# First raw Bass version of the fused LoRA gated MLP plus per-sequence channel mix, with split float32r matmuls and hand-written semaphores

A Trainium2 kernel in raw Bass, reviewed for correctness before it was run.

## The reference

~~~python
import numpy as np
import jax
import jax.numpy as jnp
def _softmax(x, axis=-1):
    return jax.nn.softmax(x, axis=axis)
def _gelu(x):
    return jax.nn.gelu(x, approximate=True)
def _silu(x):
    return jax.nn.silu(x)
def _sigmoid(x):
    return jax.nn.sigmoid(x)
def _layernorm(x, axis=-1, eps=1e-05):
    m = jnp.mean(x, axis=axis, keepdims=True)
    v = jnp.var(x, axis=axis, keepdims=True)
    return (x - m) / jnp.sqrt(v + eps)
def _scatter_add(tgt, idx, src, axis=0):
    return tgt.at[idx].add(src)
def _segment_sum(src, seg, n):
    return jax.ops.segment_sum(src, seg, n)
kernel_name = 'mk_cond_resid_d2_seqx_r8_4ebedf'
def setup_inputs(seed: int=0):
    np.random.seed(seed)
    _w = jnp.asarray
    def _rec_inputs():
        import jax
        import jax.numpy as jnp
        _rk = jax.random.key(seed)
        x = 7.22e-05 + 1 * jax.random.normal(jax.random.fold_in(_rk, 1), (64, 32, 512), jnp.float32)
        _lenS = 32 - jax.random.randint(jax.random.fold_in(_rk, 7), (64,), 0, max(1, 32 // 4) + 1, jnp.int32)
        _lenS2 = 32 - jax.random.randint(jax.random.fold_in(_rk, 8), (64,), 0, max(1, 32 // 4) + 1, jnp.int32)
        itok_B_2_6 = jax.random.randint(jax.random.fold_in(_rk, 11), (64,), 2, 7, jnp.int32)
        itok_B_0_15 = jax.random.randint(jax.random.fold_in(_rk, 12), (64,), 0, 16, jnp.int32)
        return (x, itok_B_2_6, itok_B_0_15)
    x, itok_B_2_6, itok_B_0_15 = _rec_inputs()
    def _L0_cond_setup():
        import jax, jax.numpy as jnp
        import numpy as np
        B, N, H, F = (4, 64, 512, 1376)
        L, R, RANK = (1, 16, 16)
        SCALE = 0.5
        key = jax.random.key(seed)
        ks = jax.random.split(key, 12)
        nrm = lambda k, shape, fan: jax.random.normal(k, shape, jnp.float32) * fan ** (-0.5)
        inp = {'x': jax.random.normal(ks[0], (B, N, H), jnp.float32), 'W_gate': nrm(ks[1], (F, H), H), 'W_up': nrm(ks[2], (F, H), H), 'W_down': nrm(ks[3], (H, F), F), 'A_gate': nrm(ks[4], (L, R, RANK, H), H), 'B_gate': nrm(ks[5], (L, R, F, RANK), RANK), 'A_up': nrm(ks[6], (L, R, RANK, H), H), 'B_up': nrm(ks[7], (L, R, F, RANK), RANK), 'A_down': nrm(ks[8], (L, R, RANK, F), F), 'B_down': nrm(ks[9], (L, R, H, RANK), RANK), 'lora_indices': jax.random.randint(ks[10], (B,), 0, R), 'layer_idx': 0}
        return inp
    _L0_cond_all = _L0_cond_setup()
    _L0_cond_in = {k: v for k, v in _L0_cond_all.items() if k in ('W_gate', 'W_up', 'W_down', 'A_gate', 'B_gate', 'A_up', 'B_up', 'A_down', 'B_down')}
    del _L0_cond_all
    def _L1_cond_setup():
        import jax, jax.numpy as jnp
        import numpy as np
        B, C, T = (64, 32, 512)
        S, D = (16, 32)
        key = jax.random.key(seed)
        k1, k2, k3 = jax.random.split(key, 3)
        x = jax.random.normal(k1, (B, C, T), dtype=jnp.float32)
        condition = jax.random.randint(k2, (B,), 0, S, dtype=jnp.int64)
        bound = float(np.sqrt(6.0 / C))
        weights = jax.random.uniform(k3, (S, C, D), dtype=jnp.float32, minval=-bound, maxval=bound)
        return {'x': x, 'condition': condition, 'weights': weights}
    _L1_cond_all = _L1_cond_setup()
    _L1_cond_in = {k: v for k, v in _L1_cond_all.items() if k in ('weights',)}
    del _L1_cond_all
    return {'x': x, 'itok_B_2_6': itok_B_2_6, 'itok_B_0_15': itok_B_0_15, 'L0_cond_W_gate': _L0_cond_in['W_gate'], 'L0_cond_W_up': _L0_cond_in['W_up'], 'L0_cond_W_down': _L0_cond_in['W_down'], 'L0_cond_A_gate': _L0_cond_in['A_gate'], 'L0_cond_B_gate': _L0_cond_in['B_gate'], 'L0_cond_A_up': _L0_cond_in['A_up'], 'L0_cond_B_up': _L0_cond_in['B_up'], 'L0_cond_A_down': _L0_cond_in['A_down'], 'L0_cond_B_down': _L0_cond_in['B_down'], 'L1_cond_weights': _L1_cond_in['weights']}
def reference(x, itok_B_2_6, itok_B_0_15, L0_cond_W_gate, L0_cond_W_up, L0_cond_W_down, L0_cond_A_gate, L0_cond_B_gate, L0_cond_A_up, L0_cond_B_up, L0_cond_A_down, L0_cond_B_down, L1_cond_weights):
    import jax
    import jax.numpy as jnp
    def _L0_cond_ref(x, W_gate, W_up, W_down, A_gate, B_gate, A_up, B_up, A_down, B_down, lora_indices, layer_idx):
        import jax, jax.numpy as jnp
        import numpy as np
        B, N, H, F = (4, 64, 512, 1376)
        L, R, RANK = (1, 16, 16)
        SCALE = 0.5
        def lora_add(base, inp, A, B):
            Ab = A[layer_idx][lora_indices]
            Bb = B[layer_idx][lora_indices]
            t = jnp.einsum('bri,bni->bnr', Ab, inp)
            return base + jnp.einsum('bor,bnr->bno', Bb, t) * SCALE
        gate = lora_add(jnp.einsum('bnh,fh->bnf', x, W_gate), x, A_gate, B_gate)
        up = lora_add(jnp.einsum('bnh,fh->bnf', x, W_up), x, A_up, B_up)
        act = jax.nn.silu(gate) * up
        down = lora_add(jnp.einsum('bnf,hf->bnh', act, W_down), act, A_down, B_down)
        return down
    def _L1_cond_ref(x, condition, weights):
        import jax, jax.numpy as jnp
        import numpy as np
        B, C, T = (64, 32, 512)
        S, D = (16, 32)
        W = weights[condition]
        return jnp.einsum('bct,bcd->bdt', x, W)
    x = x + _L0_cond_ref(x, L0_cond_W_gate, L0_cond_W_up, L0_cond_W_down, L0_cond_A_gate, L0_cond_B_gate, L0_cond_A_up, L0_cond_B_up, L0_cond_A_down, L0_cond_B_down, itok_B_2_6, 0)
    x = x + _L1_cond_ref(x, itok_B_0_15, L1_cond_weights)
    return x
_drawn_inputs = setup_inputs
def setup_inputs(seed=0):
    import zlib
    import numpy as np
    out = dict(_drawn_inputs(seed))
    spreads = {}
    factors = {}
    for name, (base, spread) in spreads.items():
        noise = np.random.default_rng([zlib.crc32(name.encode()), seed]).standard_normal(out[name].shape)
        drawn = base * np.exp(spread * noise) if base else spread * noise
        out[name] = jnp.asarray(drawn.astype(out[name].dtype))
    for name, factor in factors.items():
        out[name] = (out[name] * factor).astype(out[name].dtype)
    return out
~~~

## The kernel

A first version; none has passed the check yet.

The kernel runs the whole two-layer residual block in one launch, sixteen tiles of four sequences each, with the MLP weights held in SBUF. Each matmul operand of the MLP is split into a float32r high part and a float32r remainder, and three products of the parts stand in for an fp32 product. Adapter and mixing rows are gathered by indirect DMA one tile ahead. The low-rank down step, residual and channel mix of a tile are carried into the next tile, so that the tensor engine stays busy, with semaphores ordering all five engines.

~~~python
from contextlib import ExitStack
import concourse.bass as bass
from concourse import mybir
F32 = mybir.dt.float32
F32R = mybir.dt.float32r
I32 = mybir.dt.int32
ALU = mybir.AluOpType
ACT = mybir.ActivationFunctionType
P = 128
SEQS, CH, H = 64, 32, 512
F = 1376
ADAPTERS, RANK = 16, 16
LORA_SCALE = 0.5
TILE_SEQS = P // CH
TILES = SEQS // TILE_SEQS
KH = H // P
RR = TILE_SEQS * RANK
SECTIONS = [(0, 512), (512, 512), (1024, F - 1024)]
NS = len(SECTIONS)
CHUNKS = [(c * P, min(P, F - c * P)) for c in range(-(-F // P))]
NC = len(CHUNKS)
A_GU = KH * 2 * RANK
A_ROW = A_GU + NC * RANK
B_ROW = 2 * F + H
WD = H + RR
HALF = WD // 2
PIECE = 1024
SLOTS = 3
def weight_pieces():
    pieces = []
    for c0, n in SECTIONS:
        for m in ("gate", "up"):
            for half in range(2):
                pieces.append((m, KH * c0 + half * 2 * n, 2 * n))
    for c in range(0, NC, 2):
        if c + 1 < NC and CHUNKS[c + 1][1] == P:
            pieces.append(("down", c, 2))
        else:
            pieces += [("down", i, 1) for i in range(c, min(c + 2, NC))]
    return pieces
PIECES = weight_pieces()
SECTION_PIECES = [4 * (s + 1) for s in range(NS)]
def section_of(chunk):
    return min(chunk // 4, NS - 1)
def build(nc, x, xT, w_gate, w_up, w_down, a_rows, b_rows, mix_rows, which, mult, lane, out):
    with ExitStack() as ctx:
        def sb(name, shape, dt=F32):
            return ctx.enter_context(nc.sbuf_tensor(name, shape, dt))
        def bank(name):
            return ctx.enter_context(nc.psum_tensor(name, [P, 512], F32))
        def sem(name):
            return ctx.enter_context(nc.semaphore(name))
        w_hi = {m: sb(f"w_{m}_hi", [P, KH * F], F32R) for m in ("gate", "up")}
        w_lo = {m: sb(f"w_{m}_lo", [P, KH * F], F32R) for m in ("gate", "up")}
        wd_hi = sb("wd_hi", [P, NC, WD], F32R)
        wd_lo = sb("wd_lo", [P, NC, WD], F32R)
        landing = sb("landing", [P, SLOTS, PIECE])
        a_raw = sb("a_raw", [P, TILE_SEQS, A_ROW])
        a_gu = sb("a_gu", [P, KH, 2, 2 * RR], F32R)
        b_raw = sb("b_raw", [RR, B_ROW])
        b_gu = sb("b_gu", [P, 2 * F], F32R)
        b_dn = sb("b_dn", [P, H], F32R)
        xT_raw = sb("xT_raw", [P, KH * P])
        xT_hi = sb("xT_hi", [P, KH * P], F32R)
        xT_lo = sb("xT_lo", [P, KH * P], F32R)
        x_sb = sb("x_sb", [P, H])
        out_sb = sb("out_sb", [P, H])
        t_mid = sb("t_mid", [P, 2 * RR])
        t_sum = sb("t_sum", [P, 2 * RR])
        t_gu = sb("t_gu", [P, 2, 2 * RR])
        t_dn = sb("t_dn", [P, 2 * RR])
        tT_hi = sb("tT_hi", [P, 2, P], F32R)
        tT_lo = sb("tT_lo", [P, 2, P], F32R)
        tdT_hi = sb("tdT_hi", [P, P], F32R)
        tdT_lo = sb("tdT_lo", [P, P], F32R)
        act = [sb(f"act{i}", [P, 512]) for i in range(2)]
        actT_hi = sb("actT_hi", [P, NC, P], F32R)
        actT_lo = sb("actT_lo", [P, NC, P], F32R)
        mix_raw = sb("mix_raw", [P, CH])
        mix_w = sb("mix_w", [P, P])
        ident = sb("ident", [P, P])
        mask = sb("mask", [P, RR])
        which_sb = sb("which_sb", [P, TILES, TILE_SEQS + 2], I32)
        mult_sb = sb("mult_sb", [P, TILE_SEQS + 2], I32)
        lane_sb = sb("lane_sb", [P, TILE_SEQS + 2], I32)
        scaled = sb("scaled", [P, TILES, TILE_SEQS + 2], I32)
        rows = sb("rows", [P, TILES, TILE_SEQS + 2], I32)
        waited = sb("waited", [1, 1], I32)
        rows_now = sb("rows_now", [P, TILE_SEQS + 1], I32)
        mix_rows_now = sb("mix_rows_now", [P, 1], I32)
        ps_gate = [bank(f"ps_gate{i}") for i in range(2)]
        ps_up = [bank(f"ps_up{i}") for i in range(2)]
        ps_down = [bank(f"ps_down{i}") for i in range(2)]
        ps_turn = bank("ps_turn")
        ps_misc = bank("ps_misc")
        w_landed = [sem(f"w_landed{i}") for i in range(SLOTS)]
        which_landed = sem("which_landed")
        xT_landed = sem("xT_landed")
        x_landed = sem("x_landed")
        a_landed = sem("a_landed")
        b_landed = sem("b_landed")
        mix_landed = sem("mix_landed")
        stored = sem("stored")
        ident_zeroed = sem("ident_zeroed")
        ident_ready = sem("ident_ready")
        mask_zeroed = sem("mask_zeroed")
        mask_ready = sem("mask_ready")
        scaled_ready = sem("scaled_ready")
        rows_ready = sem("rows_ready")
        rows_copied = sem("rows_copied")
        mix_rows_copied = sem("mix_rows_copied")
        w_hi_ready = sem("w_hi_ready")
        xT_hi_ready = sem("xT_hi_ready")
        a_gu_hi_ready = sem("a_gu_hi_ready")
        b_gu_hi_ready = sem("b_gu_hi_ready")
        a_dn_hi_ready = sem("a_dn_hi_ready")
        b_dn_hi_ready = sem("b_dn_hi_ready")
        t_mid_ready = sem("t_mid_ready")
        tT_hi_ready = sem("tT_hi_ready")
        tdT_hi_ready = sem("tdT_hi_ready")
        silu_ready = sem("silu_ready")
        actT_hi_ready = sem("actT_hi_ready")
        w_ready = sem("w_ready")
        xT_ready = sem("xT_ready")
        a_gu_ready = sem("a_gu_ready")
        b_gu_ready = sem("b_gu_ready")
        a_dn_ready = sem("a_dn_ready")
        b_dn_ready = sem("b_dn_ready")
        t_sum_ready = sem("t_sum_ready")
        t_gu_ready = sem("t_gu_ready")
        tT_ready = sem("tT_ready")
        t_dn_ready = sem("t_dn_ready")
        tdT_ready = sem("tdT_ready")
        act_ready = sem("act_ready")
        actT_ready = sem("actT_ready")
        mix_ready = sem("mix_ready")
        h_ready = sem("h_ready")
        out_ready = sem("out_ready")
        t_done = sem("t_done")
        xT_used = sem("xT_used")
        section_done = sem("section_done")
        t_turned = sem("t_turned")
        td_turned = sem("td_turned")
        act_turned = sem("act_turned")
        down_done = sem("down_done")
        down_lora_done = sem("down_lora_done")
        mix_done = sem("mix_done")
        def w_at(w, s, k):
            c0, n = SECTIONS[s]
            return w[:, KH * c0 + k * n:KH * c0 + (k + 1) * n]
        block = ctx.enter_context(nc.Block())
        @block.sync
        def _(sp):
            def load_xT(t):
                sp.dma_start(xT_raw[:, :], xT[bass.ds(t * P, P), :]).then_inc(xT_landed, 16)
            def load_x(t):
                sp.dma_start(x_sb[:, :], x[bass.ds(t * P, P), :]).then_inc(x_landed, 16)
            def store(t):
                sp.wait_ge(out_ready, t + 1)
                sp.dma_start(out[bass.ds(t * P, P), :], out_sb[:, :]).then_inc(stored, 16)
            sp.dma_start(which_sb[:, :, :], which).then_inc(which_landed, 16)
            sp.dma_start(mult_sb[:, :], mult).then_inc(which_landed, 16)
            sp.dma_start(lane_sb[:, :], lane).then_inc(which_landed, 16)
            load_xT(0)
            for n, (m, at, cols) in enumerate(PIECES):
                if n >= SLOTS:
                    sp.wait_ge(w_ready, n - SLOTS + 1)
                slot = landing[:, n % SLOTS, :]
                if m == "down":
                    k = CHUNKS[at][1]
                    sp.dma_start(slot[0:k, 0:cols * H].rearrange("p (c n) -> p c n", n=H),
                                 w_down[at * P:at * P + cols * k, :].rearrange("(c p) n -> p c n", p=k))\
                      .then_inc(w_landed[n % SLOTS], 16)
                else:
                    src = w_gate if m == "gate" else w_up
                    sp.dma_start(slot[:, 0:cols], src[:, at:at + cols]).then_inc(w_landed[n % SLOTS], 16)
            sp.wait_ge(xT_ready, 1)
            load_xT(1)
            load_x(0)
            with sp.Fori(2, TILES) as t:
                sp.wait_ge(xT_ready, t)
                load_xT(t)
                store(t - 2)
                load_x(t - 1)
            for t in (TILES - 2, TILES - 1):
                store(t)
                if t + 1 < TILES:
                    load_x(t + 1)
            sp.wait_ge(stored, 16 * TILES)
        @block.gpsimd
        def _(pool):
            pool.memset(ident[:, :], 0.0).then_inc(ident_zeroed, 1)
            pool.wait_ge(ident_zeroed, 1)
            pool.affine_select(out=ident[:, :], in_=ident[:, :], compare_op=ALU.not_equal, fill=1.0, base=0,
                               pattern=[[-1, P]], channel_multiplier=1).then_inc(ident_ready, 1)
            pool.wait_ge(rows_ready, 1)
            def indirect_after(semaphore, value):
                pool.wait_ge(semaphore, value)
                pool.tensor_tensor(waited[:, :], lane_sb[0:1, 0:1], lane_sb[0:1, 0:1], ALU.add)
            def gathers(t, first=False):
                if not first:
                    pool.wait_ge(a_dn_ready, t)
                    pool.wait_ge(b_dn_ready, t)
                now = rows[:, bass.ds(t, 1), :].rearrange("p o c -> p (o c)")
                pool.tensor_copy(rows_now[:, :], now[:, 0:TILE_SEQS + 1])\
                    .then_inc(rows_copied, 1)
                indirect_after(rows_copied, t + 1)
                for q in range(TILE_SEQS):
                    pool.indirect_dma_start(
                        a_raw[:, q, :], None, a_rows,
                        bass.IndirectOffsetOnAxis(ap=rows_now[:, q:q + 1], axis=0)).then_inc(a_landed, 16)
                pool.indirect_dma_start(
                    b_raw[:, :], None, b_rows,
                    bass.IndirectOffsetOnAxis(ap=rows_now[0:RR, TILE_SEQS:TILE_SEQS + 1], axis=0))\
                    .then_inc(b_landed, 16)
                if not first:
                    pool.wait_ge(mix_ready, t)
                pool.tensor_copy(mix_rows_now[:, :], now[:, TILE_SEQS + 1:TILE_SEQS + 2]).then_inc(mix_rows_copied, 1)
                indirect_after(mix_rows_copied, t + 1)
                pool.indirect_dma_start(
                    mix_raw[:, :], None, mix_rows,
                    bass.IndirectOffsetOnAxis(ap=mix_rows_now[:, :], axis=0))\
                    .then_inc(mix_landed, 16)
            gathers(0, first=True)
            with pool.Fori(1, TILES) as t:
                gathers(t)
        @block.scalar
        def _(sc):
            def hi(dst, src):
                return nc.scalar.activation(dst, src, ACT.Copy)
            def split_x(t, first=False):
                sc.wait_ge(xT_landed, 16 * (t + 1))
                if not first:
                    sc.wait_ge(xT_used, t)
                hi(xT_hi[:, :], xT_raw[:, :]).then_inc(xT_hi_ready, 1)
            def split_a_gu(t, first=False):
                sc.wait_ge(a_landed, 16 * TILE_SEQS * (t + 1))
                if not first:
                    sc.wait_ge(t_done, t)
                hi(a_gu[:, :, 0, :].rearrange("p k (q c) -> p q k c", q=TILE_SEQS),
                   a_raw[:, :, 0:A_GU].rearrange("p q (k c) -> p q k c", k=KH)).then_inc(a_gu_hi_ready, 1)
            def split_b_gu(t, first=False):
                sc.wait_ge(b_landed, 16 * (t + 1))
                if not first:
                    sc.wait_ge(section_done, NS * t)
                hi(b_gu[0:RR, :], b_raw[:, 0:2 * F]).then_inc(b_gu_hi_ready, 1)
            def split_weights(n0, n1):
                for n in range(n0, n1):
                    m, at, cols = PIECES[n]
                    sc.wait_ge(w_landed[n % SLOTS], 16 * (n // SLOTS + 1))
                    slot = landing[:, n % SLOTS, :]
                    if m == "down":
                        k = CHUNKS[at][1]
                        hi(wd_hi[0:k, at:at + cols, 0:H],
                           slot[0:k, 0:cols * H].rearrange("p (c n) -> p c n", n=H)).then_inc(w_hi_ready, 1)
                    else:
                        hi(w_hi[m][:, at:at + cols], slot[:, 0:cols]).then_inc(w_hi_ready, 1)
            def turn_td(t):
                sc.wait_ge(td_turned, t + 1)
                hi(tdT_hi[:, :], ps_turn[:, 0:P]).then_inc(tdT_hi_ready, 1)
            def silu(t, s):
                n = SECTIONS[s][1]
                sc.wait_ge(section_done, NS * t + s + 1)
                if s == 2:
                    sc.wait_ge(act_turned, NS * t + 1)
                nc.scalar.activation(act[s % 2][:, 0:n], ps_gate[s % 2][:, 0:n], ACT.Silu).then_inc(silu_ready, 1)
            def act_hi(t, s):
                sc.wait_ge(act_turned, NS * t + s + 1)
                for c in range(4 * s, min(4 * s + 4, NC)):
                    if CHUNKS[c][1] < P:
                        continue
                    last = c
                c0, m = 4 * s, last + 1 - 4 * s
                i = hi(actT_hi[:, c0:c0 + m, :], ps_turn[:, 0:m * P].rearrange("p (c n) -> p c n", n=P))
                if s == NS - 1:
                    k = CHUNKS[-1][1]
                    i = hi(actT_hi[0:k, NC - 1, :], ps_turn[0:k, m * P:(m + 1) * P])
                i.then_inc(actT_hi_ready, 1)
            def tile(t, first=False):
                if first:
                    split_x(t, first)
                    split_a_gu(t, first)
                    split_weights(0, SECTION_PIECES[0])
                split_b_gu(t, first)
                if not first:
                    turn_td(t - 1)
                sc.wait_ge(t_done, t + 1)
                hi(t_mid[:, :], ps_misc[:, 2 * RR:4 * RR]).then_inc(t_mid_ready, 1)
                sc.wait_ge(t_turned, t + 1)
                hi(tT_hi[:, :, :], ps_turn[:, 0:2 * P].rearrange("p (g n) -> p g n", g=2)).then_inc(tT_hi_ready, 1)
                if first:
                    split_weights(SECTION_PIECES[0], SECTION_PIECES[1])
                silu(t, 0)
                act_hi(t, 0)
                if first:
                    split_weights(SECTION_PIECES[1], SECTION_PIECES[2])
                hi(wd_hi[:, :, H:WD].rearrange("p c (q r) -> p q c r", q=TILE_SEQS),
                   a_raw[:, :, A_GU:A_ROW].rearrange("p q (c r) -> p q c r", c=NC)).then_inc(a_dn_hi_ready, 1)
                if not first:
                    sc.wait_ge(down_lora_done, t)
                hi(b_dn[0:RR, :], b_raw[:, 2 * F:B_ROW]).then_inc(b_dn_hi_ready, 1)
                silu(t, 1)
                act_hi(t, 1)
                if first:
                    split_weights(SECTION_PIECES[2], len(PIECES))
                silu(t, 2)
                act_hi(t, 2)
            def next_splits(t):
                split_x(t)
                split_a_gu(t)
            tile(0, first=True)
            with sc.Fori(1, TILES) as t:
                next_splits(t)
                tile(t)
            turn_td(TILES - 1)
        @block.vector
        def _(ve):
            def lo(dst, src, hi_part):
                return nc.vector.tensor_tensor(dst, src, hi_part.bitcast(F32), ALU.subtract)
            def split_x(t):
                ve.wait_ge(xT_hi_ready, t + 1)
                lo(xT_lo[:, :], xT_raw[:, :], xT_hi[:, :]).then_inc(xT_ready, 1)
            def split_a_gu(t):
                ve.wait_ge(a_gu_hi_ready, t + 1)
                lo(a_gu[:, :, 1, :].rearrange("p k (q c) -> p q k c", q=TILE_SEQS),
                   a_raw[:, :, 0:A_GU].rearrange("p q (k c) -> p q k c", k=KH),
                   a_gu[:, :, 0, :].rearrange("p k (q c) -> p q k c", q=TILE_SEQS)).then_inc(a_gu_ready, 1)
            def split_b_gu(t):
                ve.wait_ge(b_gu_hi_ready, t + 1)
                lo(b_gu[RR:2 * RR, :], b_raw[:, 0:2 * F], b_gu[0:RR, :]).then_inc(b_gu_ready, 1)
            def split_weights(n0, n1):
                for n in range(n0, n1):
                    m, at, cols = PIECES[n]
                    ve.wait_ge(w_hi_ready, n + 1)
                    slot = landing[:, n % SLOTS, :]
                    if m == "down":
                        k = CHUNKS[at][1]
                        lo(wd_lo[0:k, at:at + cols, 0:H], slot[0:k, 0:cols * H].rearrange("p (c n) -> p c n", n=H),
                           wd_hi[0:k, at:at + cols, 0:H]).then_inc(w_ready, 1)
                    else:
                        lo(w_lo[m][:, at:at + cols], slot[:, 0:cols], w_hi[m][:, at:at + cols]).then_inc(w_ready, 1)
            def twice(ap, lead):
                o = ap.rearrange("p (o q r) -> p o q r", o=1, q=TILE_SEQS) if lead is None else lead
                return o.to_broadcast([P, 2, TILE_SEQS, RANK])
            mask2 = twice(mask[:, :], None)
            def mask_td(t):
                ve.wait_ge(down_done, t + 1)
                nc.vector.tensor_tensor(
                    t_dn[:, :].rearrange("p (o q r) -> p o q r", o=2, q=TILE_SEQS),
                    twice(ps_down[1][:, HALF - RR:HALF], None), mask2, ALU.mult).then_inc(t_dn_ready, 1)
            def mask_t(t):
                ve.wait_ge(t_mid_ready, t + 1)
                nc.vector.tensor_tensor(t_sum[:, :], ps_misc[:, 0:2 * RR], t_mid[:, :], ALU.add)\
                    .then_inc(t_sum_ready, 1)
                ve.wait_ge(t_sum_ready, t + 1)
                by_seq = t_sum[:, :].rearrange("p (o q g r) -> p o q g r", o=1, q=TILE_SEQS, g=2)
                for g in range(2):
                    last = nc.vector.tensor_tensor(
                        t_gu[:, g, :].rearrange("p (o q r) -> p o q r", o=2, q=TILE_SEQS),
                        twice(None, by_seq[:, :, :, g, :]), mask2, ALU.mult)
                last.then_inc(t_gu_ready, 1)
            def turn_td(t):
                ve.wait_ge(tdT_hi_ready, t + 1)
                lo(tdT_lo[:, :], ps_turn[:, 0:P], tdT_hi[:, :]).then_inc(tdT_ready, 1)
            def turn_t(t):
                ve.wait_ge(tT_hi_ready, t + 1)
                lo(tT_lo[:, :, :], ps_turn[:, 0:2 * P].rearrange("p (g n) -> p g n", g=2), tT_hi[:, :, :])\
                    .then_inc(tT_ready, 1)
            def spread_mix(t):
                ve.wait_ge(mix_landed, 16 * (t + 1))
                for q in range(TILE_SEQS):
                    r = slice(q * CH, (q + 1) * CH)
                    last = nc.vector.tensor_copy(mix_w[r, r], mix_raw[r, :])
                last.then_inc(mix_ready, 1)
            def residual_h(t):
                ve.wait_ge(x_landed, 16 * (t + 1))
                ve.wait_ge(down_lora_done, t + 1)
                nc.vector.tensor_tensor(x_sb[:, 0:HALF], x_sb[:, 0:HALF], ps_down[0][:, 0:HALF], ALU.add)
                nc.vector.tensor_tensor(x_sb[:, HALF:H], x_sb[:, HALF:H], ps_down[1][:, 0:H - HALF], ALU.add)\
                    .then_inc(h_ready, 1)
            def residual_out(t, first=False):
                ve.wait_ge(mix_done, t + 1)
                if not first:
                    ve.wait_ge(stored, 16 * t)
                nc.vector.tensor_tensor(out_sb[:, :], x_sb[:, :], ps_misc[:, 0:H], ALU.add).then_inc(out_ready, 1)
            def gating(t, s):
                n = SECTIONS[s][1]
                ve.wait_ge(silu_ready, NS * t + s + 1)
                nc.vector.tensor_tensor(act[s % 2][:, 0:n], act[s % 2][:, 0:n], ps_up[s % 2][:, 0:n], ALU.mult)\
                    .then_inc(act_ready, 1)
            def act_lo(t, s):
                ve.wait_ge(actT_hi_ready, NS * t + s + 1)
                c0 = 4 * s
                m = sum(n == P for _, n in CHUNKS[c0:c0 + 4])
                i = lo(actT_lo[:, c0:c0 + m, :], ps_turn[:, 0:m * P].rearrange("p (c n) -> p c n", n=P),
                       actT_hi[:, c0:c0 + m, :])
                if s == NS - 1:
                    k = CHUNKS[-1][1]
                    i = lo(actT_lo[0:k, NC - 1, :], ps_turn[0:k, m * P:(m + 1) * P], actT_hi[0:k, NC - 1, :])
                i.then_inc(actT_ready, 1)
            def tile(t, first=False):
                split_x(t)
                split_a_gu(t)
                if first:
                    split_weights(0, SECTION_PIECES[0])
                split_b_gu(t)
                if not first:
                    mask_td(t - 1)
                mask_t(t)
                if not first:
                    turn_td(t - 1)
                turn_t(t)
                if not first:
                    spread_mix(t - 1)
                    residual_h(t - 1)
                if first:
                    split_weights(SECTION_PIECES[0], SECTION_PIECES[1])
                gating(t, 0)
                act_lo(t, 0)
                if first:
                    split_weights(SECTION_PIECES[1], SECTION_PIECES[2])
                ve.wait_ge(a_dn_hi_ready, t + 1)
                lo(wd_lo[:, :, H:WD].rearrange("p c (q r) -> p q c r", q=TILE_SEQS),
                   a_raw[:, :, A_GU:A_ROW].rearrange("p q (c r) -> p q c r", c=NC),
                   wd_hi[:, :, H:WD].rearrange("p c (q r) -> p q c r", q=TILE_SEQS)).then_inc(a_dn_ready, 1)
                ve.wait_ge(b_dn_hi_ready, t + 1)
                lo(b_dn[RR:2 * RR, :], b_raw[:, 2 * F:B_ROW], b_dn[0:RR, :]).then_inc(b_dn_ready, 1)
                gating(t, 1)
                if not first:
                    residual_out(t - 1, first=isinstance(t, int))
                act_lo(t, 1)
                if first:
                    split_weights(SECTION_PIECES[2], len(PIECES))
                gating(t, 2)
                act_lo(t, 2)
            nc.vector.memset(mix_w[:, :], 0.0).then_inc(mask_zeroed, 1)
            nc.vector.memset(mask[:, :], 0.0).then_inc(mask_zeroed, 1)
            ve.wait_ge(mask_zeroed, 2)
            for q in range(TILE_SEQS):
                last = nc.vector.memset(mask[q * CH:(q + 1) * CH, q * RANK:(q + 1) * RANK], LORA_SCALE)
            last.then_inc(mask_ready, 1)
            ve.wait_ge(which_landed, 48)
            each = [P, TILES, TILE_SEQS + 2]
            nc.vector.tensor_tensor(scaled[:, :, :], which_sb[:, :, :],
                                    mult_sb[:, :].rearrange("p (o c) -> p o c", o=1).to_broadcast(each),
                                    ALU.mult).then_inc(scaled_ready, 1)
            ve.wait_ge(scaled_ready, 1)
            nc.vector.tensor_tensor(rows[:, :, :], scaled[:, :, :],
                                    lane_sb[:, :].rearrange("p (o c) -> p o c", o=1).to_broadcast(each),
                                    ALU.add).then_inc(rows_ready, 1)
            ve.wait_ge(mask_ready, 1)
            tile(0, first=True)
            with ve.Fori(1, TILES) as t:
                tile(t)
            mask_td(TILES - 1)
            turn_td(TILES - 1)
            spread_mix(TILES - 1)
            residual_h(TILES - 1)
            residual_out(TILES - 1)
        @block.tensor
        def _(pe):
            def base(ps, m, s):
                n = SECTIONS[s][1]
                for k in range(KH):
                    x_hi, x_lo = xT_hi[:, k * P:(k + 1) * P], xT_lo[:, k * P:(k + 1) * P]
                    pe.matmul(ps[:, 0:n], x_hi, w_at(w_hi[m], s, k), start=(k == 0), stop=False)
                    pe.matmul(ps[:, 0:n], x_hi, w_at(w_lo[m], s, k), start=False, stop=False)
                    last = pe.matmul(ps[:, 0:n], x_lo, w_at(w_hi[m], s, k), start=False, stop=False)
                return last
            def lora(ps, g, s):
                c0, n = SECTIONS[s]
                b = b_gu[:, g * F + c0:g * F + c0 + n]
                pe.matmul(ps[:, 0:n], tT_hi[:, g, :], b, start=False, stop=False)
                return pe.matmul(ps[:, 0:n], tT_lo[:, g, :], b, start=False, stop=True)
            def low_rank(t, first=False):
                pe.wait_ge(xT_ready, t + 1)
                pe.wait_ge(a_gu_ready, t + 1)
                if not first:
                    pe.wait_ge(out_ready, t - 1)
                for k in range(KH):
                    x_hi, x_lo = xT_hi[:, k * P:(k + 1) * P], xT_lo[:, k * P:(k + 1) * P]
                    pe.matmul(ps_misc[:, 0:4 * RR], x_hi, a_gu[:, k, :, :].rearrange("p s c -> p (s c)"),
                              start=(k == 0), stop=(k == KH - 1), skip_group_check=True)
                    last = pe.matmul(ps_misc[:, 0:2 * RR], x_lo, a_gu[:, k, 0, :], start=False,
                                     stop=(k == KH - 1), skip_group_check=True)
                last.then_inc(t_done, 1)
            def turn_act(t, s):
                pe.wait_ge(act_ready, NS * t + s + 1)
                if s == 0:
                    pe.wait_ge(tT_ready, t + 1)
                else:
                    pe.wait_ge(actT_ready, NS * t + s)
                for i, (c0, n) in enumerate(CHUNKS[4 * s:4 * s + 4]):
                    at = c0 - SECTIONS[s][0]
                    last = pe.transpose(ps_turn[0:n, i * P:(i + 1) * P], act[s % 2][:, at:at + n], ident[:, :])
                last.then_inc(act_turned, 1)
            def down_chunks(t, c0, c1):
                for c in range(c0, c1):
                    if c == c0 or c % 4 == 0:
                        pe.wait_ge(actT_ready, NS * t + section_of(c) + 1)
                    k = CHUNKS[c][1]
                    for a, w, go in ((actT_hi, wd_hi, c == 0), (actT_hi, wd_lo, False), (actT_lo, wd_hi, False)):
                        for half in range(2):
                            last = pe.matmul(ps_down[half][:, 0:HALF], a[0:k, c, :],
                                             w[0:k, c, half * HALF:(half + 1) * HALF],
                                             start=go, stop=(c == NC - 1 and a is actT_lo))
                return last
            def turn_td(t):
                pe.wait_ge(t_dn_ready, t + 1)
                pe.wait_ge(actT_ready, NS * (t + 1))
                pe.transpose(ps_turn[:, 0:P], t_dn[:, :], ident[:, :]).then_inc(td_turned, 1)
            def down_lora(t):
                pe.wait_ge(tdT_ready, t + 1)
                for td in (tdT_hi, tdT_lo):
                    stop = td is tdT_lo
                    pe.matmul(ps_down[0][:, 0:HALF], td[:, :], b_dn[:, 0:HALF], start=False, stop=stop,
                              skip_group_check=True)
                    last = pe.matmul(ps_down[1][:, 0:H - HALF], td[:, :], b_dn[:, HALF:H], start=False, stop=stop,
                                     skip_group_check=True)
                last.then_inc(down_lora_done, 1)
            def mix(t):
                pe.wait_ge(mix_ready, t + 1)
                pe.wait_ge(h_ready, t + 1)
                pe.matmul(ps_misc[:, 0:H], mix_w[:, :], x_sb[:, :], start=True, stop=True).then_inc(mix_done, 1)
            def tile(t, first=False):
                low_rank(t, first)
                if first:
                    pe.wait_ge(w_ready, SECTION_PIECES[0])
                else:
                    pe.wait_ge(act_ready, NS * t)
                base(ps_gate[0], "gate", 0)
                if not first:
                    turn_td(t - 1)
                base(ps_up[0], "up", 0)
                pe.wait_ge(t_gu_ready, t + 1)
                if not first:
                    pe.wait_ge(tdT_ready, t)
                for g in range(2):
                    last = pe.transpose(ps_turn[:, g * P:(g + 1) * P], t_gu[:, g, :], ident[:, :])
                last.then_inc(t_turned, 1)
                if not first:
                    down_lora(t - 1)
                if first:
                    pe.wait_ge(w_ready, SECTION_PIECES[1])
                base(ps_gate[1], "gate", 1)
                pe.wait_ge(b_gu_ready, t + 1)
                pe.wait_ge(tT_ready, t + 1)
                lora(ps_gate[0], 0, 0)
                lora(ps_up[0], 1, 0).then_inc(section_done, 1)
                if not first:
                    mix(t - 1)
                base(ps_up[1], "up", 1)
                turn_act(t, 0)
                lora(ps_gate[1], 0, 1)
                lora(ps_up[1], 1, 1).then_inc(section_done, 1)
                if first:
                    pe.wait_ge(w_ready, SECTION_PIECES[2])
                base(ps_gate[0], "gate", 2)
                turn_act(t, 1)
                base(ps_up[0], "up", 2).then_inc(xT_used, 1)
                lora(ps_gate[0], 0, 2)
                lora(ps_up[0], 1, 2).then_inc(section_done, 1)
                if first:
                    pe.wait_ge(w_ready, len(PIECES))
                pe.wait_ge(a_dn_ready, t + 1)
                down_chunks(t, 0, 8)
                turn_act(t, 2)
                down_chunks(t, 8, NC).then_inc(down_done, 1)
            pe.wait_ge(ident_ready, 1)
            tile(0, first=True)
            with pe.Fori(1, TILES) as t:
                tile(t)
            turn_td(TILES - 1)
            down_lora(TILES - 1)
            mix(TILES - 1)
def kernel(x, itok_B_2_6, itok_B_0_15, L0_cond_W_gate, L0_cond_W_up, L0_cond_W_down, L0_cond_A_gate,
           L0_cond_B_gate, L0_cond_A_up, L0_cond_B_up, L0_cond_A_down, L0_cond_B_down, L1_cond_weights):
    import numpy as np
    import concourse.bacc as bacc
    from concourse.bass_utils import run_bass_kernel_spmd
    x = np.asarray(x)
    rows = x.reshape(SEQS * CH, H)
    def by_section(w):
        w = np.asarray(w).T.reshape(KH, P, F)
        return np.concatenate([w[:, :, c:c + n].transpose(1, 0, 2).reshape(P, KH * n) for c, n in SECTIONS], axis=1)
    def a_by_feature(a):
        return np.asarray(a)[0].reshape(ADAPTERS, RANK, KH, P).transpose(0, 3, 2, 1)
    a_down = np.asarray(L0_cond_A_down)[0]
    a_down_padded = np.zeros((ADAPTERS, RANK, NC * P), a_down.dtype)
    a_down_padded[:, :, :F] = a_down
    a_rows = np.concatenate([
        np.stack([a_by_feature(L0_cond_A_gate), a_by_feature(L0_cond_A_up)], axis=3).reshape(ADAPTERS * P, A_GU),
        a_down_padded.reshape(ADAPTERS, RANK, NC, P).transpose(0, 3, 2, 1).reshape(ADAPTERS * P, NC * RANK),
    ], axis=1)
    b_rows = np.concatenate([
        np.asarray(b)[0].transpose(0, 2, 1).reshape(ADAPTERS * RANK, -1)
        for b in (L0_cond_B_gate, L0_cond_B_up, L0_cond_B_down)], axis=1)
    adapter = np.asarray(itok_B_2_6).astype(np.int32, copy=False).reshape(TILES, TILE_SEQS)
    cond = np.asarray(itok_B_0_15).astype(np.int32, copy=False).reshape(TILES, TILE_SEQS)
    which = np.concatenate([
        np.broadcast_to(adapter, (P, TILES, TILE_SEQS)),
        np.tile(adapter.repeat(RANK, axis=1).T, (P // RR, 1))[:, :, None],
        cond.repeat(CH, axis=1).T[:, :, None],
    ], axis=2)
    p = np.arange(P, dtype=np.int32)
    mult = np.tile(np.array([P] * TILE_SEQS + [RANK, CH], np.int32), (P, 1))
    lane = np.stack([p] * TILE_SEQS + [p % RANK, p % CH], axis=1)
    arrays = {
        "x": rows,
        "xT": rows.reshape(TILES, P, KH, P).transpose(0, 3, 2, 1).reshape(TILES * P, KH * P),
        "w_gate": by_section(L0_cond_W_gate),
        "w_up": by_section(L0_cond_W_up),
        "w_down": np.asarray(L0_cond_W_down).T,
        "a_rows": a_rows,
        "b_rows": b_rows,
        "mix_rows": np.asarray(L1_cond_weights).reshape(ADAPTERS * CH, CH),
        "which": which,
        "mult": mult,
        "lane": lane,
    }
    nc = bacc.Bacc("TRN2", target_bir_lowering=False, num_devices=1, dynamic_dma_scratch_size=4096)
    arrays = {f"in_{k}": np.ascontiguousarray(v) for k, v in arrays.items()}
    args = [nc.dram_tensor(k, v.shape, mybir.dt.from_np(v.dtype), kind="ExternalInput").ap()
            for k, v in arrays.items()]
    out = nc.dram_tensor("out", (SEQS * CH, H), F32, kind="ExternalOutput").ap()
    build(nc, *args, out)
    result = run_bass_kernel_spmd(nc, [arrays], core_ids=[0])
    return result.results[0]["out"].reshape(SEQS, CH, H)
~~~

## The check

The check is the build for the chip, then a run in the instruction-level simulator with its race detector on. The run must end, and the outputs must be finite and agree with the reference within bounds. The ways it can end:

A. it passes
B. a data race: two accesses to the same memory (SBUF, PSUM or DRAM) that nothing orders, a PSUM bank conflict among them
C. a semaphore race: a wait that different increments can meet, or an increment or clear that is not ordered with a wait and can change what the wait sees
D. deadlock or hang: instructions wait on each other for ever, whether the build finds the cycle, the simulator stops, or the run times out
E. NaN or inf turns up in an output or on the way
F. wrong values: finite, but they differ from the reference by more than the check allows
G. a read of memory that was never written or still holds another tile's data, or an access out of bounds
H. the build refuses the kernel: no space, an operand or instruction that the hardware rules do not allow, or a check of the builder such as low-precision accumulation
I. the chip stops the program with an error

## The review, before the run

**ps_turn (five uses per tile).** `turn_td(t-1)` waits `actT_ready, NS * (t + 1)` in its own index. The `t_gu` transposes wait `tdT_ready, t`. `turn_act` waits `tT_ready, t + 1` for section 0, then `actT_ready, NS * t + s`. Each of these counts comes from VectorE's `lo`, which itself waits for ScalarE's `hi`. Both readers are therefore finished before PE overwrites, and the two never read the bank together.

**ps_misc.** ScalarE copies columns 128:256, `t_mid_ready` lets VectorE add, and `t_gu_ready` is waited by PE before `mix(t-1)`. `low_rank(t)` waits `out_ready, t - 1`, which covers `residual_out(t-2)`, the reader of the last mix. At t=1 that wait is for 0, which is correct.

**ps_down.** `mask_td` reads columns 224:288 before `t_dn_ready`, and `down_lora` accumulates only after that. `residual_h` finishes before `h_ready`, which PE waits for in `mix(t-1)` before `down_chunks(t)` restarts the bank. `start` is set only at c=0, once per bank. `stop` leaves the written bits set, so the later `start=False` accumulation is sound.

**ps_gate and ps_up.** Section 2 reuses bank 0 after `turn_act(t, 0)` has waited for section 0's `act_ready`. The next tile waits `act_ready, NS * t`.

**SBUF reuse.**
- `a_raw` and `b_raw` are regathered after `a_dn_ready` and `b_dn_ready`, VectorE's last reads, which follow ScalarE's.
- `wd_hi[:, :, H:WD]` is rewritten after ScalarE's `td_turned` wait, which PE signals after `down_chunks(t-1)`.
- `b_dn` waits `down_lora_done`; `b_gu` waits `section_done, NS * t`; `xT_hi` waits `xT_used`; `a_gu` waits `t_done`.
- `act[0]` in section 2 waits `act_turned, NS * t + 1`.
- `x_sb` is reloaded after `out_ready`; `out_sb` is rewritten after `stored`.
- `mix_w` is rewritten after `mix_done`, through `residual_out`.

**Counts.** There are 18 weight pieces: 12 for gate/up, five down pairs, and one 96-row piece. Slot reuse waits `n - SLOTS + 1`. PE waits for 4, 8, 12 and 18. `a_landed` needs all four gathers, 64 per tile. `which_landed` needs 48. Stores end at 256. No DMA shares a semaphore with an unwaited DMA of an earlier round.

**Deadlock.** In tile 0 the sync engine is held by `w_ready`, but nothing in tile 0 needs `x_sb` or `xT` of tile 1. Pool's mix gather for tile 1 waits for `mix_ready` 1, after its adapter gathers are issued. The orders `turn_td`, `tT_hi` agree on PE, ScalarE and VectorE.

**Same-engine hazards.** `t_sum`, `scaled`, `mask`, `ident` and both row copies have self-waits. Repeated writes of `waited` are separated by the `rows_copied` and `mix_rows_copied` waits.

**Space.** SBUF comes to about 219,980 bytes per partition. With 4,096 bytes of DMA scratch it fits 229,376. PSUM uses exactly eight banks.

**Layout and uninitialised reads.** Chunk 10 uses `0:k` with k=96 everywhere, and A_down is zero-padded. `b_gu` and `b_dn` fill both partition halves. Row indices are adapter·128+p, adapter·16+p%16 and cond·32+p%32, at most a few thousand, so exact in fp32. `mix_w[c, d]` as stationary matches `bct,bcd->bdt`. The 0.5 scale sits in `mask` for all three projections.

**Operand rules.** No VectorE op has two PSUM inputs, as the Trainium skill's PSUM page requires. Both inputs of `lo(b_gu[RR:2 * RR, :], ...)` start at partition 0, the same quadrant, as its VectorE page advises; only the output moves to partition 64. Every float32r operand is produced by ScalarE or VectorE, with even widths.

**Numerics.** The dropped lo·lo product is negligible, and the mix is plain fp32.

**Least trust.** The Pool path, `indirect_after` with a reduced descriptor scratch, together with builder acceptance of the float32r outputs and `skip_group_check` accumulation. No line of the code contradicts a stated rule there.

A 73%, B 7%, C 2%, D 3%, E 1%, F 4%, G 2%, H 7%, I 1%

Forecast: A

## The result

The version passed the check.

## Why

The check passed, and no earlier try or ablation is shown. The reasons below are therefore read from the code, and every slip named is "not run".

**ps_turn.** One bank takes five sets of transposes per tile in the loop. Before the `t_gu` transposes, PE has `pe.wait_ge(tdT_ready, t)`. The neighbouring `t_gu_ready` wait could not replace it. VectorE runs `mask_t(t)` before `turn_td(t - 1)`, so `t_gu_ready` rises while VectorE's `lo(tdT_lo[:, :], ps_turn[:, 0:P], ...)` may still be ahead. Without the `tdT_ready` wait, PE could overwrite the bank under that read.

**ps_misc.** The bank holds the low-rank sums and then the mix. `low_rank` waits `pe.wait_ge(out_ready, t - 1)`. The `- 1` matters. In PE's code `low_rank(t)` comes before `mix(t - 1)`, and `residual_out(t - 1)` on VectorE waits for that mix. A wait for `t` would leave PE at `low_rank(t)`, waiting for a count that depends on its own later `mix(t - 1)`. That would be a deadlock.

**ps_gate[0].** `turn_act(t, 0)` stands before `base(ps_gate[0], "gate", 2)`. Its `act_ready` wait shows that silu and gating have finished with section 0. With the two calls exchanged, section 2 could overwrite `ps_gate[0]` while ScalarE reads it.

**ps_down.** `go` is true only for `c == 0` in the first product, and `down_lora` uses `start=False`. The result therefore accumulates 33 chunk products and then the two LoRA products. A `start` in `down_lora` would have replaced the MLP sum with finite wrong values.

**Gather buffers.** `pool.wait_ge(a_dn_ready, t)` and `pool.wait_ge(b_dn_ready, t)` hold back the next gather until VectorE's last reads. Those reads come after ScalarE's reads of the same rows. Without these waits the DMA could land under a reader.

**Weight landing.** Each slot has its own `w_landed` semaphore. A slot is reloaded only after `sp.wait_ge(w_ready, n - SLOTS + 1)`, so one piece's arrival cannot stand in for another's.

**Numerics.** `lo` subtracts `hi_part.bitcast(F32)`, the high part as stored. The remainder therefore accounts for whatever rounding the high copy made. Subtracting anything but the stored value would lose that correction.

**Space.** By the review's count, tensors take about 219,980 of 229,376 bytes per partition. About 9,396 bytes remain, so `dynamic_dma_scratch_size=4096` fits if it is counted in bytes per partition. A scratch much above twice that would not fit.

**Not settled.** Some waits are doubled by program order: `silu`'s `act_turned` wait for section 2 follows an equal wait in `act_hi(t, 0)`. The pass does not show which waits are necessary. It does not show whether the dummy add in `indirect_after` is needed, what `skip_group_check` suppresses, or how far the outputs lie inside the bounds.

## On a chip

Timing and the exact rounding of float32r copies and products on silicon remain open; nothing shown measures them. The Silu result also depends on the chip's tables: the Trainium skill's page "ScalarE: Activation LUTs" says that functions are piecewise cubics with per-function error budgets, so agreement with the reference would have to be measured again.

## The review in hindsight

The forecast was right. The deciding step was following each PSUM bank through both readers to the next PE write, above all the finding that the counts PE waits on for `ps_turn` come from VectorE's `lo`, which itself follows ScalarE's `hi`. The `low_rank` count was also worked at the edge, t=1, rather than assumed.

Two closures were looser than they read. The review says that repeated writes of `waited` "are separated by the `rows_copied` and `mix_rows_copied` waits". Those semaphores are raised by the row copies; the add into `waited` raises none. The waits do separate the adds, but through a link the review left out: each awaited copy follows the earlier add in Pool's queue and covers partition 0, the partition of the add.

The place named for least trust, the Pool path and builder acceptance, was closed with "No line of the code contradicts a stated rule there". That is absence of an objection rather than a guarantee, and the remaining probability on H reflects it. The build accepted those points and the simulator ran them without a fault; the run does not settle how they behave on a chip.

## What to carry to other kernels

When one PSUM bank serves several uses per tile, list every reader of each use and check that the semaphore PE waits on is raised by the last of them, or by later compute on its engine or behind a wait for it; a nearby semaphore from the same engine may rise too early. In a software-pipelined loop, work out each offset such as `t - 1` against the code order of the waiting engine, because one tile too many can make an engine wait for its own later instruction. For split-precision operands, check that the remainder is computed from the high part as stored.
